# A change to a kernel

A Trainium2 kernel in raw Bass. Each change is traced through the code before it is run; then its result is given, and at the end why.

## The inputs

From the reference program:

~~~python
kernel_name = 'mk_metaformer_d4_conv_nhwc256_r4_afb31f'
~~~

The reference program's inputs, by name, type and shape:

~~~text
x: float32 [16, 16, 16, 64]
L0_conv_w1: float32 [64]
L0_conv_b1: float32 [1]
L0_conv_w2: float32 [64]
L0_conv_b2: float32 [1]
L0_conv_w3: float32 [64]
L0_conv_b3: float32 [1]
L0_ffn_attention_mask: float32 [8, 1, 1, 1024]
L0_ffn_wr: float32 [64, 1]
L0_ffn_br: float32 [1]
L0_ffn_w1: float32 [64, 256]
L0_ffn_b1: float32 [256]
L0_ffn_w2: float32 [256, 64]
L0_ffn_b2: float32 [64]
L1_conv_om_kernel: float32 [3, 3, 64, 27]
L1_conv_om_bias: float32 [27]
L1_conv_kernel: float32 [576, 64]
L1_conv_bias: float32 [64]
L1_ffn_gate_w: float32 [64, 8]
L1_ffn_gate_b: float32 [8]
L1_ffn_W1: float32 [8, 64, 128]
L1_ffn_b1: float32 [8, 128]
L1_ffn_W2: float32 [8, 128, 64]
L1_ffn_b2: float32 [8, 64]
L2_conv_W: float32 [64, 64]
L2_ffn_router_w: float32 [8, 64]
L2_ffn_w1: float32 [8, 64, 64]
L2_ffn_b1: float32 [8, 64]
L2_ffn_w2: float32 [8, 64, 64]
L2_ffn_b2: float32 [8, 64]
L3_conv_w: float32 [64, 64, 3, 3]
L3_conv_b: float32 [64]
L3_conv_u1: complex64 [64, 1, 1, 1]
L3_conv_u2: complex64 [1, 64, 1, 1]
L3_conv_u3: complex64 [1, 1, 3, 1]
L3_ffn_Wr: float32 [64, 8]
L3_ffn_br: float32 [8]
L3_ffn_ln_g: float32 [8, 64]
L3_ffn_ln_b: float32 [8, 64]
L3_ffn_W1: float32 [8, 64, 256]
L3_ffn_b1: float32 [8, 256]
L3_ffn_W2: float32 [8, 256, 64]
L3_ffn_b2: float32 [8, 64]
~~~

## The kernel

This version passes the check below. Parts that the changes do not touch are left out, as marked.

~~~python
from contextlib import ExitStack
import concourse.bass as bass
from concourse import mybir
F32 = mybir.dt.float32
F32R = mybir.dt.float32r
BF16 = mybir.dt.bfloat16
I32 = mybir.dt.int32
ALU = mybir.AluOpType
ACT = mybir.ActivationFunctionType
AX = mybir.AxisListType
P = 128
C = 64
IMG = 16
NT = 4
BLK = NT * P
PIX = IMG * IMG
E = 8
# ... lines 18 to 26 left out
MOE = {3: 8, 5: 4, 7: 16}
CHUNK0 = {1: 0, 3: 16, 5: 80, 7: 112}
MOE0 = {3: 0, 5: 8, 7: 16}
PAIRS = E // 2
PAIR0 = {3: 0, 5: 32, 7: 64}
STEP0 = {0: 0, 1: 4, 2: 8, 5: 16}
CREDIT = 2
PAIR_CREDIT = 4
def units_of(s):
    if s == 5:
        return [(c,) for c in range(MOE[s])]
    return [(c, c + 1) for c in range(0, MOE[s], 2)]
# ... lines 39 to 45 left out
def metaformer(nc, a, out):
    ctx = ExitStack()
    with ctx:
        def sb(name, shape, dt=F32):
            return ctx.enter_context(nc.sbuf_tensor(name, shape, dt))
        def sem(name):
            return ctx.enter_context(nc.semaphore(name))
        banks = ctx.enter_context(nc.psum_tensor("banks", [P, 8, 512], F32))
        bank = [banks[:, i, :] for i in range(8)]
# ... lines 55 to 57 left out
        VT = [sb(f"VT{u}", [C, BLK]) for u in range(2)]
        VS = [sb(f"VS{u}", [P, BLK], F32R) for u in range(2)]
# ... lines 60 to 81 left out
        before = sb("before", [P, 2, PIX])
# ... lines 83 to 100 left out
        Ex = view(scratch, 4 * BLK, (NT, PIX))
# ... lines 102 to 110 left out
        wrow = sb("wrow", [P, BLK])
# ... lines 112 to 116 left out
        tmp = sb("tmp", [P, NT, C])
        OMK = view(scratch, 0, (TAPS, 3 * TAPS))
        OMK_hi = sb("OMK_hi", [P, TAPS, 3 * TAPS], F32R)
        OMK_lo = sb("OMK_lo", [P, TAPS, 3 * TAPS], F32R)
        omb = sb("omb", [3 * TAPS, 1])
        omt = sb("omt", [3 * TAPS, BLK])
        KC = view(scratch, 256, (TAPS, C))
        KC_hi = sb("KC_hi", [P, TAPS * C], F32R)
        KC_lo = sb("KC_lo", [P, TAPS * C], F32R)
        kcb = sb("kcb", [P, 1])
        emask = sb("emask", [P, NT, TAPS])
        mask = sb("mask", [P, NT, TAPS])
        hats = sb("hats", [P, 2, NT * TAPS, IMG])
        rest = sb("rest", [P, 2, NT * TAPS, IMG])
        offs = sb("offs", [P, NT, 2 * TAPS])
        HB = [sb(f"HB{u}", [P, NT * TAPS, HAT], BF16) for u in range(2)]
        HT = sb("HT", [HAT, 2, 2, BLK], BF16)
        XR = sb("XR", [P, 3, BLK])
        S = view(scratch, 0, (3, 2, BLK))
        Z = [view(region, u * NT * TAPS * C, (NT, TAPS * C)) for u in range(2)]
        Wg = {3: sb("Wg3", [P, E]), 5: sb("Wg5", [P, E]), 7: sb("Wg7", [C, E])}
        bg = {3: sb("bg3", [P, E]), 7: sb("bg7", [P, E])}
        W1 = {1: view(region, 0, (2, P)), 3: view(region, 256, (E, P)), 5: view(region, 1280, (E // 2, P)),
              7: view(region, 1792, (2 * E, P))}
        W1_hi = {s: sb(f"W1_hi{s}", [P, W1[s].shape[1], P], F32R) for s in W1}
        W1_lo = {s: sb(f"W1_lo{s}", [P, W1[s].shape[1], P], F32R) for s in W1}
        W2 = {3: sb("W2_3", [P, E, C]), 5: sb("W2_5", [P, E // 2, 2 * C]), 7: sb("W2_7", [P, 2 * E, C])}
        b1 = {3: sb("b1_3", [P, E]), 5: sb("b1_5", [P, E // 2]), 7: sb("b1_7", [P, 2 * E])}
        b2 = {3: sb("b2_3", [P, PAIRS]), 5: sb("b2_5", [P, PAIRS]), 7: sb("b2_7", [P, PAIRS])}
        wgrow = sb("wgrow", [E, C])
        lng = sb("lng", [E, 2, C])
        lngT = sb("lngT", [P, 2, E])
        hid = view(scratch, 0, (4, BLK))
        lg = sb("lg", [P, NT, E])
        ex = sb("ex", [P, NT, E])
        mx = sb("mx", [P, NT])
        sc = sb("sc", [P, NT, E])
        oh1 = sb("oh1", [P, NT, E])
        oh2 = sb("oh2", [P, NT, E])
        l2 = sb("l2", [P, NT, E])
        zz = sb("zz", [P, NT])
        m2 = sb("m2", [P, NT])
        ex2 = sb("ex2", [P, NT])
        cwf = sb("cwf", [P, NT, E])
        cw = [sb(f"cw{u}", [P, NT, 2 * E], F32R) for u in range(2)]
        cwT = sb("cwT", [2 * E, BLK], F32R)
# ... lines 163 to 168 stand in the diff
        inv2 = [sb(f"inv2{u}", [P, NT]) for u in range(2)]
        relu = [view(region, 2 * BLK * u, (2, BLK)) for u in range(2)]
        sim = [view(region, 2 * BLK * (2 + u), (2, BLK)) for u in range(2)]
        tval = [sb(f"tval{u}", [P, NT, C]) for u in range(2)]
        Ko = sb("Ko", [C, C, TAPS])
        Ki = sb("Ki", [C, TAPS, C])
        Ki_hi = sb("Ki_hi", [P, TAPS, C], F32R)
        Ki_lo = sb("Ki_lo", [P, TAPS, C], F32R)
        c6b = sb("c6b", [P, C])
        ct = sb("ct", [C, BLK])
        ubc = sb("ubc", [P, 3, 2])
        va = sb("va", [C, 2])
        vb = sb("vb", [C, 2])
        vc = sb("vc", [P, 2, 3])
        dc = sb("dc", [P, 2, 2, 3])
        qv = sb("qv", [P, 2, TAPS])
        T1 = sb("T1", [C, 2, TAPS])
        U = sb("U", [C, 3, TAPS])
        msum = sb("msum", [P, 2 * TAPS + 4])
        Mm = sb("Mm", [P, 2, TAPS])
        cp = sb("cp", [P, 2, 2, TAPS])
        cs = sb("cs", [P, 2, TAPS])
        cs3 = sb("cs3", [P, 2, 3])
        sqv = sb("sqv", [P, 2, 2, 3])
        sq3 = sb("sq3", [P, 2, 3])
        bsq = sb("bsq", [C, 2])
        asq = sb("asq", [C, 2])
        au = sb("au", [C, 2])
        nsq = sb("nsq", [P, 4])
        nrm = sb("nrm", [P, 4])
        half = sb("half", [P, 4])
        minus1 = sb("minus1", [P, 1])
        scl = sb("scl", [P, 12])
        invsig = sb("invsig", [P, 1])
        x_loaded = sem("x_loaded")
        first_loaded = sem("first_loaded")
        w_loaded = sem("w_loaded")
        w2_zeroed = sem("w2_zeroed")
        vec_step = sem("vec_step")
        pool_step = sem("pool_step")
        consts_ready = sem("consts_ready")
        set_pe = sem("set_pe")
        set_vec = sem("set_vec")
        var_ready = sem("var_ready")
        rstd_ready = sem("rstd_ready")
        v_ready = sem("v_ready")
        v_turned = sem("v_turned")
        vt_ready = sem("vt_ready")
        var2_ready = sem("var2_ready")
        rstd2_ready = sem("rstd2_ready")
        xn_ready = sem("xn_ready")
        xn_turned = sem("xn_turned")
        xt_ready = sem("xt_ready")
        hi_ready = sem("hi_ready")
        vp_ready = sem("vp_ready")
        omt_psum = sem("omt_psum")
        omt_ready = sem("omt_ready")
        yt_ready = sem("yt_ready")
        y_turned = sem("y_turned")
        block_done = sem("block_done")
        a_rows = sem("a_rows")
        a_bias = sem("a_bias")
        a_exp = sem("a_exp")
        a_feat = sem("a_feat")
        a_gate = sem("a_gate")
        b_row = sem("b_row")
        h_psum = sem("h_psum")
        h_ready = sem("h_ready")
        l2_done = sem("l2_done")
        y_ready = sem("y_ready")
        logits_ready = sem("logits_ready")
        lg_ready = sem("lg_ready")
        ex_ready = sem("ex_ready")
        cw_ready = sem("cw_ready")
        cw_turned = sem("cw_turned")
        cwt_ready = sem("cwt_ready")
        wide_psum = sem("wide_psum")
# ... lines 246 to 251 stand in the diff
        dist_ready = sem("dist_ready")
        dist_abs = sem("dist_abs")
        hat_made = sem("hat_made")
        hb_ready = sem("hb_ready")
        hb_done = sem("hb_done")
        z_psum = sem("z_psum")
        z_copied = sem("z_copied")
        ht_psum = sem("ht_psum")
        ht_ready = sem("ht_ready")
        xr_psum = sem("xr_psum")
        xr_ready = sem("xr_ready")
        yr_psum = sem("yr_psum")
        s_ready = sem("s_ready")
        s_used = sem("s_used")
        e_psum = sem("e_psum")
        t_psum = sem("t_psum")
        relu_ready = sem("relu_ready")
        sim_ready = sem("sim_ready")
        tval_ready = sem("tval_ready")
        ch_req = sem("ch_req")
        ch_pe = sem("ch_pe")
        ch_act = sem("ch_act")
        sig_ready = sem("sig_ready")
        stored = sem("stored")
        x_v = a["x"].rearrange("b h w c -> (b h w) c").rearrange("(t p) c -> p t c", p=P)
        out_v = out.rearrange("b h w c -> (b h w) c").rearrange("(t p) c -> p t c", p=P)
        def row(ap):
            return ap.rearrange("(o n) -> o n", o=1)
        def col(ap):
            return ap.rearrange("(n o) -> n o", o=1)
        def bcast(ap, n):
            return row(ap).to_broadcast([n, ap.shape[0]])
        first_loads = [
            (gbias[:, 0:1], bcast(a["L0_conv_b1"], P)), (gbias[:, 1:2], bcast(a["L0_conv_b2"], P)),
            (gbias[:, 2:3], bcast(a["L0_conv_b3"], P)), (gbias[:, 3:4], bcast(a["L0_ffn_br"], P)),
            (Ko[:], a["L3_conv_w"].rearrange("o i h w -> o i (h w)")),
            (va[:], a["u1"]), (vb[:], a["u2"]),
            (ubc[:].rearrange("p h r -> p (h r)"), bcast(a["u3"].rearrange("h r -> (h r)"), P)),
        ]
        loads = [
            (W2b[:], a["L0_ffn_w2"].rearrange("(n p) c -> p n c", p=P)),
            (b1b[:], a["L0_ffn_b1"].rearrange("(n p) -> p n", p=P)), (b2b[:], row(a["L0_ffn_b2"])),
            (omb[:], col(a["L1_conv_om_bias"])),
            (bg[3][:], bcast(a["L1_ffn_gate_b"], P)),
            (W2[3][:], a["L1_ffn_W2"].rearrange("e h c -> h e c")),
            (b1[3][:], a["L1_ffn_b1"].rearrange("e h -> h e")),
# ... lines 298 to 339 left out
        def turned_hats(j):
            return bank[7][0:HAT, j * BLK // 2:(j + 1) * BLK // 2].bitcast(BF16)
# ... lines 342 to 357 left out
        def _(pool):
            steps = [0]
            def link(ins):
                steps[0] += 1
                ins.then_inc(pool_step, 1)
                pool.wait_ge(pool_step, steps[0])
# ... lines 364 to 479 left out
                add(nsq[:, 2:4], sums[:, :, 0], sums[:, :, 1])
                link(pool.tensor_tensor(nrm[:], nsq[:], half[:], ALU.pow))
                inverse(0, nrm[:, 0:1], None)
                inverse(1, nrm[:, 1:2], factor(0))
                mul(factor(3), factor(0), factor(1))
                mul(factor(4), factor(3), factor(0))
                inverse(5, nrm[:, 2:3], factor(4))
                mul(factor(6), factor(4), factor(5))
                mul(factor(7), factor(4), factor(6))
                inverse(8, nrm[:, 3:4], factor(7))
                mul(factor(9), factor(7), factor(8))
                mul(factor(10), factor(9), factor(6))
                pool.tensor_scalar(Mm[:].rearrange("p r k -> p (r k)"), msum[:, 0:2 * TAPS], factor(10), None, ALU.mult)
                pool.tensor_scalar(vc[:, 0], dc[:, 1, 0], factor(3), None, ALU.mult)
                pool.tensor_scalar(vc[:, 1], dc[:, 1, 1], factor(3), -1.0, ALU.mult, ALU.mult)
                link(pool.tensor_scalar(va[:], au[:], scl[0:C, 9:10], None, ALU.mult))
                pool.nop().then_inc(ch_req, 1)
            def rewind():
                pool.sem_clear(pool_step)
                steps[0] = 0
            pool.wait_ge(first_loaded, 16 * (2 + len(first_loads)))
            link(pool.tensor_scalar(vb[:, 1:2], vb[:, 1:2], -1.0, None, ALU.mult))
            link(pool.tensor_copy(vc[:], ubc[:].rearrange("p h r -> p r h")))
            pool.nop().then_inc(ch_req, 1)
            pool.wait_ge(ch_act, 2)
            link(pool.tensor_copy(Mm[:].rearrange("p r k -> p (r k)"), msum[:, 0:2 * TAPS]))
            rewind()
            def sigma():
                d_step()
                squares(1)
                link(pool.tensor_tensor(nrm[:, 0:1], nsq[:, 0:1], half[:, 0:1], ALU.pow))
                link(pool.tensor_scalar(factor(0), nrm[:, 0:1], 1e-12, None, ALU.add))
                link(pool.tensor_tensor(factor(1), nsq[:, 0:1], minus1[:], ALU.pow))
                pool.tensor_tensor(invsig[:], factor(0), factor(1), ALU.mult).then_inc(sig_ready, 1)
            def prep(b, s):
                if s == 8:
                    return
                pool.wait_ge(var_ready, b + (NB * s + 1))
                pool.tensor_tensor(rstd[:], vareps[:], neghalf[:], ALU.pow).then_inc(rstd_ready, 1)
                if s == 7:
                    pool.wait_ge(var2_ready, b + 1)
                    pool.tensor_tensor(rstd[:], vareps[:], neghalf[:], ALU.pow).then_inc(rstd2_ready, 1)
            def powers(m, s):
                pool.wait_ge(lg_ready, m + 1)
                if s == 3:
                    pool.tensor_tensor(ex[:].rearrange("p t e -> p (t e)"), euler[:],
# ... lines 526 to 531 stand in the diff
                    first_half = step is not None and (u == 0 or s == 2)
                    second_half = step is not None and (u == 1 or s == 2)
                    if s not in MOE and first_half:
                        seg1(step)
                    if s in (0, 1) and second_half:
                        seg3(step)
                    if u == 0:
                        prep(i * 2 + 2 - wrap, s_next)
                    elif not wrap:
                        prep(i * 2 + 3, s)
                    if s in MOE and first_half:
                        seg1(step)
                    if s in MOE and (u == 0 or not wrap):
# ... lines 545 to 550 stand in the diff
                        if not (s == 5 and wrap):
                            front()
                        rewind()
            prep(0, 0)
            for s in range(8):
                prep(1, s)
                if s == 0:
                    front()
                    rewind()
                if s in MOE:
                    powers(MOE0[s], s)
                if s == 6:
                    sigma()
                trips(pool, s, body)
        @block.scalar
        def _(act):
            def copy_turned(dst, ready):
                for h in range(2):
                    ins = act.activation(dst.rearrange("c (m h n) -> c m h n", m=2, h=2)[:, :, h, :],
                                         bank[6][h * C:(h + 1) * C, 0:2 * P].rearrange("c (m n) -> c m n", m=2), ACT.Copy)
                ins.then_inc(ready, 1)
            def pad(b, s, u):
                act.wait_ge(vt_ready, b + (NB * s + 1))
                act.activation(VP[u][:, :, 1:IMG + 1, 1:IMG + 1],
                               VS[u][:].rearrange("c (m y x) -> c m y x", m=2, y=IMG), ACT.Copy).then_inc(vp_ready, 1)
            def prep_router(b, s, u):
                act.wait_ge(v_turned, b + (NB * s + 1 + CREDIT))
                if s in (4, 7):
                    copy_turned(VT[u][:], vt_ready)
            def prep(b, s, u, padded=True, routed=False):
                if not routed:
                    prep_router(b, s, u)
                if s == 7:
                    act.wait_ge(xn_turned, b + 1)
                if s in SPLIT0:
                    copy_turned(VS[u][0:C], hi_ready)
                if s in PADDED and padded:
                    pad(b, s, u)
            def slot1(n):
                act.wait_ge(ch_pe, n * 3 + 3)
                act.activation(T1[:], bank[6][0:C, 256:256 + 2 * TAPS].rearrange("p (k r) -> p r k", r=2),
                               ACT.Copy).then_inc(ch_act, 1)
            def slot2(n):
                act.wait_ge(ch_pe, n * 3 + 4)
                v = bank[6][0:C, 256:256 + 2 * TAPS].rearrange("p (k r) -> p r k", r=2)
                act.activation(U[:, 0, :], v[:, 1, :], ACT.Copy, scale=-1.0)
                act.activation(U[:, 1:3, :], v, ACT.Copy).then_inc(ch_act, 1)
            def slot3(n):
                act.wait_ge(ch_pe, n * 3 + 5)
                act.activation(msum[:], bank[6][:, 280:280 + 2 * TAPS + 4], ACT.Copy).then_inc(ch_act, 1)
            def prep_ahead(i, u, s, s_next, wrap):
                if u == 0 and s_next < 8:
                    prep(i * 2 + 2 - wrap, s_next, 0)
                elif u == 1 and not wrap:
                    prep(i * 2 + 3, s, 1)
            def gate_stage(i, s, s_next, wrap):
                for u in range(2):
                    b = i * 2 + u
                    act.wait_ge(a_bias, b + 1)
                    for t in range(NT):
                        ins = act.activation(Ex[:, t, :], bank[2 * u][:, (t // 2) * PIX:(t // 2 + 1) * PIX], ACT.Exp,
                                             bias=ebias[:, t:t + 1], scale=x1[:, t:t + 1],
# ... lines 613 to 620 left out
            def hidden(i, u, s, c, func, bias):
                per = 2 if s == 1 else MOE[s]
# ... lines 623 to 657 left out
            def ht_out(g, slot, taps):
                act.wait_ge(ht_psum, g + 1)
                act.activation(HT[:, slot, 0:taps, :].rearrange("r k n -> r (k n)"),
                               bank[7][0:HAT, 0:taps * BLK // 2].bitcast(BF16), ACT.Copy).then_inc(ht_ready, 1)
# ... lines 662 to 681 left out
            def deform_stage(i, s, s_next, wrap):
                for u in range(2):
# ... lines 684 to 706 left out
                    elif not wrap:
# ... lines 708 to 729 left out
            def gelus(i, u, s, unit):
                per = MOE[s]
# ... lines 732 to 740 left out
            def wide_out(p, j):
                act.wait_ge(wide_psum, p + 1)
                act.wait_ge(pair_used, p + 1)
                act.activation(cwide[:, j, :], bank[4][:, :], ACT.Copy).then_inc(wide_copied, 1)
            def expert_start(s):
                gelus(0, 0, s, units_of(s)[0])
                prep(1, s, 1)
                cw_out(MOE0[s])
            def expert_stage(i, s, s_next, wrap):
                units = units_of(s)
                for u in range(2):
                    m = i * 2 + (MOE0[s] + u)
                    p = i * (2 * PAIRS) + (PAIR0[s] + u * PAIRS)
                    more = u == 0 or not wrap
                    for q, unit in enumerate(units):
# ... lines 756 to 760 left out
                        elif more:
# ... lines 762 to 766 left out
                        if s == 7 and more and not (wrap and u == 0) and q == 5:
                            prep_router(i * 2 + (u + 2), s, u)
                    if u == 0 and s_next < 8:
                        prep(i * 2 + 2 - wrap, s_next, 0, routed=(s == 7))
                    elif u == 1 and not wrap:
                        prep(i * 2 + 3, s, 1, routed=(s == 7))
                    if more:
                        cw_out(m + 1)
            def similarities(m, u):
                for j in range(2):
                    act.wait_ge(e_psum, m + (j + 1))
                    act.activation(relu[u][:, j, :], bank[2 * u + j][:, :], ACT.Relu).then_inc(relu_ready, 1)
                act.wait_ge(relu_ready, m + 2)
                act.activation(sim[u].rearrange("p m n -> p (m n)"), relu[u].rearrange("p m n -> p (m n)"),
                               ACT.Square).then_inc(sim_ready, 1)
            def attention_stage(i, s, s_next, wrap):
                for u in range(2):
                    if u == 0 or not wrap:
                        similarities(i * 4 + 2 * (u + 1), 1 - u)
                    prep_ahead(i, u, s, s_next, wrap)
            def conv_stage(i, s, s_next, wrap):
                for u in range(2):
                    prep_ahead(i, u, s, s_next, wrap)
            act.preload_act_table(ACT.Exp)
            slot2(-1)
            act.wait_ge(ch_pe, 2)
            act.activation(msum[:, 0:2 * TAPS], bank[6][:, 280:280 + 2 * TAPS], ACT.Copy).then_inc(ch_act, 1)
            prep(0, 0, 0)
            prep(1, 0, 1)
            trips(act, 0, gate_stage)
            act.preload_act_table(ACT.Gelu_apprx_tanh)
            prep(1, 1, 1)
            trips(act, 1, topk_stage)
            act.preload_act_table(ACT.Exp)
            deform_start(2)
            trips(act, 2, deform_stage)
            act.preload_act_table(ACT.Gelu)
            for s, stage in enumerate((expert_stage, attention_stage, expert_stage, conv_stage, expert_stage), 3):
                if s in MOE:
                    expert_start(s)
                else:
                    prep(1, s, 1)
                if s == 4:
                    similarities(0, 0)
                trips(act, s, stage)
        @block.tensor
        def _(pe):
            pe.sem_inc(v_turned, CREDIT)
            pe.sem_inc(l2_done, 4)
            pe.sem_inc(s_used, 3)
            pe.wait_ge(consts_ready, 2)
            pe.wait_ge(first_loaded, 16 * (2 + len(first_loads)))
            for k in range(TAPS):
                ins = pe.transpose(bank[k // 8][0:C, (k % 8) * C:(k % 8 + 1) * C], Ko[:, :, k], ident[0:C, 0:C])
            ins.then_inc(set_pe, 1)
            def later_weights():
                pe.wait_ge(w_loaded, 16 * len(loads))
                pe.transpose(bank[2][0:C, 0:E], wgrow[:], ident[0:E, 0:E])
                for j in range(2):
                    ins = pe.transpose(bank[2][0:C, E * (j + 1):E * (j + 2)], lng[:, j, :], ident[0:E, 0:E])
                ins.then_inc(set_pe, 1)
                pe.wait_ge(set_vec, 2)
                for c in range(MOE[7]):
                    ins = pe.matmul(bank[3][:, c:c + 1], W1[7][0:C, c, :], lngT[0:C, 1, c // 2:c // 2 + 1],
                                    start=True, stop=True)
                ins.then_inc(set_pe, 1)
                pe.wait_ge(set_vec, 3)
            def times(weights, vec):
                for k in range(TAPS):
                    ins = pe.matmul(bank[6][0:C, 256 + 2 * k:258 + 2 * k], weights(k), vec[:], start=True, stop=True)
                ins.then_inc(ch_pe, 1)
            def contract(vec):
                m = bank[6][:, 280:280 + 2 * TAPS]
                pe.matmul(m, vec[:, 0:1].to_broadcast([C, P]), U[:, 0:2, :].rearrange("p r k -> p (r k)"),
                          start=True, stop=False)
                pe.matmul(m, vec[:, 1:2].to_broadcast([C, P]), U[:, 1:3, :].rearrange("p r k -> p (r k)"),
                          start=False, stop=True).then_inc(ch_pe, 1)
            def slot1(n):
                pe.wait_ge(ch_req, n * 3 + 1)
                pe.matmul(bank[6][:, 276:277], ones[0:C, 0:P], ones[0:C, 0:1], start=True, stop=True)
                times(lambda k: Ko[:, :, k], va)
            def slot2(n):
                pe.wait_ge(ch_act, n * 3 + 3)
                pe.wait_ge(ch_req, n * 3 + 2)
                pe.matmul(bank[6][:, 298:300], ones[0:C, 0:P], bsq[:], start=True, stop=True)
                times(lambda k: Ki[:, k, :], vb)
            def slot3(n):
                pe.wait_ge(ch_act, n * 3 + 4)
                pe.wait_ge(ch_req, n * 3 + 3)
                pe.matmul(bank[6][:, 300:302], ones[0:C, 0:P], asq[:], start=True, stop=True)
                contract(au)
            pe.wait_ge(set_vec, 1)
            pe.wait_ge(ch_req, 1)
            times(lambda k: Ki[:, k, :], vb)
            pe.wait_ge(ch_act, 1)
            contract(va)
            pe.wait_ge(ch_act, 2)
            def turn_v(b, s, u):
# ... lines 865 to 884 left out
            def prep_ahead(part, i, u, s, s_next, wrap):
                if u == 0 and s_next < 8:
                    part(i * 2 + 2 - wrap, s_next, 0)
                elif u == 1 and not wrap:
# ... lines 889 to 1007 left out
            def deform_stage(i, s, s_next, wrap):
                for u in range(2):
# ... lines 1010 to 1020 left out
                    def tap(k):
# ... lines 1022 to 1026 left out
                        elif k % 2:
                            pe.wait_ge(s_ready, n + (k - 1 + 1 + 3))
                        elif k == 2:
# ... lines 1030 to 1066 left out
                    elif not wrap:
# ... lines 1068 to 1098 left out
                    if not wrap:
                        pe.wait_ge(vp_ready, b + 3)
                        pe.wait_ge(z_copied, z + NT)
                        offsets(u)
                        pe.wait_ge(omt_ready, b + 3)
                    pe.wait_ge(yt_ready, b + 1)
                    turn_output(bank[1][:, PIX:2 * PIX])
                    if not wrap:
                        turn_offsets()
            def logits(m, s, u):
                for t in range(NT):
                    v = VT[u][:, t * P:(t + 1) * P] if s == 7 else tokens(u, t)
                    ins = pe.matmul(bank[7][:, E * t:E * (t + 1)], v, Wg[s][:], start=True, stop=True)
                ins.then_inc(logits_ready, 1)
            def first(i, u, s, unit):
                per = MOE[s]
                for c in unit:
                    n = i * (2 * per) + (CHUNK0[s] + u * per + c)
                    w = weight_of(s, c)
                    pe.wait_ge(h_ready, n + 1)
                    exact(bank[c % 2][:, :], W1_hi[s][:, w, :], W1_lo[s][:, w, :], u % 2).then_inc(h_psum, 1)
            def second(i, u, s, q):
                per, units = MOE[s], units_of(s)
                unit = units[q]
                j = pair_of(s, unit[0])
                p = i * (2 * PAIRS) + (PAIR0[s] + u * PAIRS + j)
                opens = q == 0 or pair_of(s, units[q - 1][0]) != j
                closes = q + 1 == len(units) or pair_of(s, units[q + 1][0]) != j
                pe.wait_ge(h_ready, i * (2 * per) + (CHUNK0[s] + u * per + unit[-1] + 1 + CREDIT))
                if opens:
                    pe.wait_ge(pair_used, p + (PAIR_CREDIT - 1))
                for c in unit:
                    w = weight_of(s, c)
                    h = c % 2
                    y = bank[2 + j % 2][:, :] if s == 5 else bank[2 + j % 2][h * C:(h + 1) * C, :]
                    ins = pe.matmul(y, W2[s][:, w, :], hid[:, c % 4, :], start=opens, stop=closes, skip_group_check=True)
                    ins.then_inc(l2_done, 1)
            def turn_cw(m, p, u):
                pe.wait_ge(cw_ready, m + 1)
                pe.wait_ge(wide_copied, p + 1)
                for t in range(NT):
                    ins = pe.transpose(bank[4][0:2 * E, t * P:(t + 1) * P], cw[u][:, t, :].bitcast(F32), ident[:])
                ins.then_inc(cw_turned, 1)
            def widen(m, p, j):
                if j == 0:
                    pe.wait_ge(cwt_ready, m + 1)
# ... lines 1145 to 1157 stand in the diff
                    pe.wait_ge(xt_ready, 1)
                else:
                    pe.wait_ge(vt_ready, NB * s + 1)
                first(0, 0, s, units_of(s)[0])
                pe.wait_ge(vt_ready, NB * s + 1)
                logits(MOE0[s], s, 0)
                prep(1, s, 1)
                turn_cw(MOE0[s], PAIR0[s], 0)
            def expert_stage(i, s, s_next, wrap):
                units = units_of(s)
                for u in range(2):
                    b = i * 2 + u
                    m = b + MOE0[s]
                    p = i * (2 * PAIRS) + (PAIR0[s] + u * PAIRS)
                    more = u == 0 or not wrap
                    for q, unit in enumerate(units):
                        j = pair_of(s, unit[0])
                        if q == 0 or pair_of(s, units[q - 1][0]) != j:
                            widen(m, p + j, j)
                        if q + 1 < len(units):
                            first(i, u, s, units[q + 1])
                        elif more:
                            if s == 7:
                                pe.wait_ge(xt_ready, b + 2)
                            first(i, u + 1, s, units[0])
                        if q == 0 and more:
                            pe.wait_ge(vt_ready, b + (NB * s + 2))
                            pe.wait_ge(lg_ready, m + 1)
                            logits(m + 1, s, 1 - u)
                        second(i, u, s, q)
                        if s in STEP0 and q == 0:
                            if not more:
                                pe.wait_ge(vt_ready, NB * (s + 1) + 1)
                            (slot1 if u == 0 else slot3)(i + STEP0[s])
                        if s in STEP0 and u == 0 and q == 2:
                            slot2(i + STEP0[s])
                        if s == 7 and q == 5:
                            prep_ahead(turn_v, i, u, s, s_next, wrap)
                    if s in STEP0:
                        pe.wait_ge(ch_act, i * 3 + (3 * STEP0[s] + (4 if u == 0 else 5)))
                    if s != 7:
                        prep_ahead(turn_v, i, u, s, s_next, wrap)
# ... lines 1200 to 1206 stand in the diff
                                    start=True, stop=True)
                ins.then_inc(t_psum, 1)
                for t in range(NT):
                    m = t // 2
                    ins = pe.matmul(bank[2 * u + m][:, (t % 2) * PIX:(t % 2 + 1) * PIX], VT[u][:, t * P:(t + 1) * P],
                                    VT[u][:, m * PIX:(m + 1) * PIX], start=True, stop=True)
                    if t % 2:
                        ins.then_inc(e_psum, 1)
            def attention_start(s):
                attention_products(0)
                prep(1, s, 1)
            def attention_stage(i, s, s_next, wrap):
                for u in range(2):
                    b = i * 2 + u
                    if u == 0 or not wrap:
                        pe.wait_ge(vt_ready, b + (NB * s + 2))
                        pe.wait_ge(tval_ready, b + 1)
                        pe.wait_ge(relu_ready, i * 4 + (2 * u + 2))
                        attention_products(1 - u)
                    pe.wait_ge(block_done, b + (NB * s + 1))
                    pe.wait_ge(sim_ready, b + 1)
                    pe.wait_ge(tval_ready, b + 1)
                    for t in range(NT):
                        m = t // 2
                        for j in range(2):
                            o = j * PIX + (t % 2) * P
                            ins = pe.matmul(bank[4 + u][:, t * C:(t + 1) * C], sim[u][:, m, o:o + P], tval[u][:, 2 * m + j, :],
                                            start=(j == 0), stop=(j == 1))
                    ins.then_inc(y_ready, 1)
                    prep_ahead(prep, i, u, s, s_next, wrap)
            def conv_stage(i, s, s_next, wrap):
                for u in range(2):
                    b = i * 2 + u
                    pe.wait_ge(vp_ready, b + (NB + 1))
                    pe.wait_ge(block_done, b + (NB * s + 1))
                    for k in range(TAPS):
                        for j, kernel in enumerate((Ki_hi, Ki_lo)):
                            ins = pe.matmul(bank[4 + u][0:C, :], kernel[:, k, :], window(u, slice(0, 2), k),
                                            start=(k == 0 and j == 0), stop=(k == TAPS - 1 and j == 1))
                    ins.then_inc(y_ready, 1)
                    prep_ahead(prep, i, u, s, s_next, wrap)
                    pe.wait_ge(yt_ready, b + (NB + 1))
                    pe.matmul(bank[2 + u][:, PIX:PIX + 1], ones[0:C, 0:P], ones[0:C, 0:1], start=True, stop=True)
                    for t in range(NT):
                        ins = pe.transpose(bank[2 + u][:, t * C:(t + 1) * C], ct[:, t * P:(t + 1) * P], ident[0:C, 0:C])
                    ins.then_inc(y_turned, 1)
            prep(0, 0, 0)
            for s, stage in enumerate((gate_stage, topk_stage, deform_stage, expert_stage, attention_stage,
# ... lines 1255 to 1259 left out
                elif s in MOE:
                    expert_start(s)
                elif s == 0:
                    gate_start(s)
                elif s == 4:
# ... lines 1265 to 1271 left out
        def _(vec):
# ... lines 1273 to 1278 left out
            def link(ins):
                mark(ins)
                settle()
            def rewind():
                if steps[0]:
                    settle()
                vec.sem_clear(vec_step)
                steps[0] = 0
            vec.sem_inc(block_done, CREDIT)
            vec.sem_inc(h_ready, CREDIT)
            vec.sem_inc(pair_used, PAIR_CREDIT)
            vec.sem_inc(wide_copied, 1)
            vec.sem_inc(s_ready, 3)
# ... lines 1292 to 1297 left out
            mark(vec.tensor_tensor(fold[:], ident[:, 0:C], ident[:, C:P], ALU.add))
# ... lines 1299 to 1311 left out
            rewind()
            def later_weights():
# ... lines 1314 to 1334 left out
                mark(vec.tensor_tensor(b1[7][:], b1[7][:], bank[3][:, 0:MOE[7]], ALU.add))
# ... lines 1336 to 1342 left out
                rewind()
# ... lines 1344 to 1380 left out
            def ahead(part, i, u, s, s_next, wrap):
                if u == 0 and s_next < 8:
                    b, s2 = i * 2 + 2 - wrap, s_next
                elif u == 1 and not wrap:
# ... lines 1385 to 1393 left out
            def gate_stage(i, s, s_next, wrap):
                for u in range(2):
# ... lines 1396 to 1431 left out
                    rewind()
            def topk_stage(i, s, s_next, wrap):
                for u in range(2):
# ... lines 1435 to 1462 left out
                    rewind()
# ... lines 1464 to 1495 left out
            def products(n, k, p):
# ... lines 1497 to 1499 left out
                xr = XR[:, k % 3, :].rearrange("p (o n) -> p o n", o=1).to_broadcast([P, 2, BLK])
                vec.tensor_tensor(S[:, k % 3], pair(p), xr, ALU.mult).then_inc(s_ready, 1)
            def deform_start(s):
# ... lines 1503 to 1510 left out
                rewind()
            def deform_stage(i, s, s_next, wrap):
                for u in range(2):
# ... lines 1514 to 1548 left out
                    rewind()
# ... lines 1550 to 1573 left out
                link(vec.tensor_tensor(oh2[:], sc[:], wide(mx[:]), ALU.is_equal))
            def weigh(m, s, u):
                vec.wait_ge(ex_ready, m + 1)
                if s == 3:
                    mark(vec.tensor_reduce(zz[:], ex[:], AX.X, ALU.add))
                    link(vec.tensor_tensor(oh1[:], oh1[:], oh2[:], ALU.add))
                    mark(vec.reciprocal(zz[:], zz[:]))
                    link(vec.tensor_tensor(oh1[:], oh1[:], ex[:], ALU.mult))
                else:
                    mark(vec.tensor_scalar(zz[:], ex2[:], 1.0, None, ALU.add))
                    link(vec.tensor_tensor(oh2[:], oh2[:], wide(ex2[:]), ALU.mult))
                    mark(vec.reciprocal(zz[:], zz[:]))
                    link(vec.tensor_tensor(oh1[:], oh1[:], oh2[:], ALU.add))
                link(vec.tensor_tensor(cwf[:], oh1[:], wide(zz[:]), ALU.mult))
                link(vec.tensor_copy(cw[u][:, :, 0:E], cwf[:]))
                vec.tensor_tensor(cw[u][:, :, E:2 * E], cwf[:], cw[u][:, :, 0:E].bitcast(F32), ALU.subtract).then_inc(cw_ready, 1)
            def weight(i, j, s, u):
                per = MOE[s]
                last = max(c for c in range(per) if pair_of(s, c) == j)
                p = i * (2 * PAIRS) + (PAIR0[s] + u * PAIRS + j)
                vec.wait_ge(l2_done, i * (2 * per) + (CHUNK0[s] + u * per + last + 1 + 4))
                vec.wait_ge(wide_copied, p + 2)
                vec.scalar_tensor_tensor(weighted[:, u, j, :], bank[2 + j % 2][:, :], b2[s][:, j:j + 1], cwide[:, j, :],
                                         ALU.add, ALU.mult).then_inc(pair_used, 1)
            def expert_start(s):
                prep_stats(1, s)
                choose(MOE0[s], s)
                prep_norm(1, s, 1)
                weigh(MOE0[s], s, 0)
                prep_split(1, s, 1)
                rewind()
            def expert_stage(i, s, s_next, wrap):
                for u in range(2):
                    b = i * 2 + u
                    m = b + MOE0[s]
                    more = u == 0 or not wrap
                    ahead(prep_stats, i, u, s, s_next, wrap)
                    weight(i, 0, s, u)
                    if more:
                        choose(m + 1, s)
                    if s == 5:
                        link(vec.tensor_tensor(xblock(b), xblock(b), V[u][:], ALU.add))
                    weight(i, 1, s, u)
                    ahead(prep_norm, i, u, s, s_next, wrap)
                    weight(i, 2, s, u)
                    if more:
                        weigh(m + 1, s, 1 - u)
                    weight(i, 3, s, u)
                    ahead(prep_split, i, u, s, s_next, wrap)
                    vec.wait_ge(out_psum, m + 1)
                    vec.tensor_tensor(xblock(b), xblock(b), bank[5][:, 0:NT * C].rearrange("p (t c) -> p t c", t=NT),
                                      ALU.add).then_inc(block_done, 1)
                    rewind()
                    vec.wait_ge(block_done, b + (NB * s + 1 + CREDIT))
            def attention_values(b, u):
                link(vec.tensor_tensor(tmp[:], V[u][:], V[u][:], ALU.mult))
                link(vec.tensor_reduce(ssq[:], tmp[:], AX.X, ALU.add))
                link(vec.tensor_scalar(ssq[:], ssq[:], 1e-12, None, ALU.max))
                link(vec.reciprocal(inv2[u][:], ssq[:]))
                vec.wait_ge(t_psum, b + 1)
                vec.tensor_tensor(tval[u][:], bank[7][:, 256:512].rearrange("p (t c) -> p t c", t=NT), scale_of(u),
                                  ALU.mult).then_inc(tval_ready, 1)
            def scale_of(u):
                return inv2[u][:].rearrange("p (t o) -> p t o", o=1).to_broadcast([P, NT, C])
            def attention_stage(i, s, s_next, wrap):
                for u in range(2):
                    b = i * 2 + u
                    ahead(prep_stats, i, u, s, s_next, wrap)
                    if u == 0 or not wrap:
                        attention_values(b + 1, 1 - u)
                    ahead(prep_norm, i, u, s, s_next, wrap)
                    vec.wait_ge(y_ready, b + 1)
                    link(vec.tensor_tensor(tmp[:], bank[4 + u][:, 0:256].rearrange("p (t c) -> p t c", t=NT), scale_of(u), ALU.mult))
                    vec.tensor_tensor(xblock(b), xblock(b), tmp[:], ALU.add).then_inc(block_done, 1)
                    ahead(prep_split, i, u, s, s_next, wrap)
                    rewind()
                    vec.wait_ge(block_done, b + (NB * s + 1 + CREDIT))
            def conv_stage(i, s, s_next, wrap):
                for u in range(2):
                    b = i * 2 + u
                    ahead(prep_stats, i, u, s, s_next, wrap)
                    link(vec.tensor_tensor(tmp[:], xblock(b), c6b[:].rearrange("p (o c) -> p o c", o=1).to_broadcast([P, NT, C]),
                                           ALU.add))
                    ahead(prep_norm, i, u, s, s_next, wrap)
                    ahead(prep_split, i, u, s, s_next, wrap)
                    vec.wait_ge(y_ready, b + (NB + 1))
                    vec.tensor_copy(ct[:], bank[4 + u][0:C, :]).then_inc(yt_ready, 1)
                    vec.wait_ge(sig_ready, 1)
                    vec.wait_ge(y_turned, b + (NB + 1))
                    vec.scalar_tensor_tensor(xblock(b), bank[2 + u][:, 0:PIX].rearrange("p (t c) -> p t c", t=NT),
                                             invsig[:, 0:1], tmp[:], ALU.mult, ALU.add).then_inc(block_done, 1)
                    rewind()
                    vec.wait_ge(block_done, b + (NB * s + 1 + CREDIT))
            prep_stats(0, 0)
            prep_norm(0, 0, 0)
            prep_split(0, 0, 0)
            rewind()
            for s, stage in enumerate((gate_stage, topk_stage, deform_stage, expert_stage, attention_stage,
                                       expert_stage, conv_stage, expert_stage)):
                if s == 2:
                    deform_start(s)
                elif s in MOE:
                    expert_start(s)
                else:
# ... lines 1678 to 1684 left out
                    rewind()
# ... lines 1686 to 1708 left out
~~~

## The check

Each version is built for the chip and then run in the instruction-level simulator with its race detector on. The run must end, and the outputs must be finite and agree with the reference within bounds. A version can fail by a data race, a semaphore race, a deadlock, NaN or inf, wrong values, a read of memory that it has not written, or a refusal by the build. The simulator fills memory that was never written with NaN and refuses most reads of bytes that still belong to an earlier tile.

## Change 1, to the kernel above

~~~diff
--- before.py
+++ after.py
@@ -163,6 +163,7 @@
         select = sb("select", [2 * E, PAIRS, P], F32R)
         cwide = sb("cwide", [P, PAIRS, BLK])
         weighted = sb("weighted", [P, 2, PAIRS, BLK])
+        summed = sb("summed", [P, 2, BLK])
         fold = sb("fold", [P, C])
         We = sb("We", [C, C])
         ssq = sb("ssq", [P, NT])
@@ -246,6 +247,7 @@
         wide_copied = sem("wide_copied")
         pair_used = sem("pair_used")
         out_psum = sem("out_psum")
+        sum_ready = sem("sum_ready")
         om_ready = sem("om_ready")
         emask_ready = sem("emask_ready")
         hat_ready = sem("hat_ready")
@@ -526,6 +528,15 @@
                                        lg[:].rearrange("p t e -> p (t e)"), ALU.pow).then_inc(ex_ready, 1)
                 else:
                     pool.tensor_tensor(ex2[:], euler[:, 0:NT], m2[:], ALU.pow).then_inc(ex_ready, 1)
+            def sum_pairs(i, s, u):
+                p = i * (2 * PAIRS) + (PAIR0[s] + u * PAIRS + PAIR_CREDIT)
+                m = i * 2 + (MOE0[s] + u)
+                for h in range(2):
+                    pool.wait_ge(pair_used, p + 2 * (h + 1))
+                    if h == 0:
+                        pool.wait_ge(out_psum, m)
+                    link(pool.tensor_tensor(summed[:, h], weighted[:, u, 2 * h, :], weighted[:, u, 2 * h + 1, :], ALU.add))
+                pool.tensor_tensor(summed[:, 0], summed[:, 0], summed[:, 1], ALU.add).then_inc(sum_ready, 1)
             def body(i, s, s_next, wrap):
                 for u in range(2):
                     step = None if s not in STEP0 else i * 2 + (STEP0[s] + u) if s == 2 else i + STEP0[s]
@@ -545,6 +556,8 @@
                         powers(i * 2 + (MOE0[s] + u + 1), s)
                     if first_half:
                         seg2(step)
+                    if s in MOE:
+                        sum_pairs(i, s, u)
                     if s not in (0, 1) and second_half:
                         seg3(step)
                     if second_half:
@@ -1145,13 +1158,12 @@
                 else:
                     pe.wait_ge(wide_copied, p + 1)
                 pe.matmul(bank[4][:, :], select[:, j, :], cwT[:], start=True, stop=True).then_inc(wide_psum, 1)
-            def turn_back(b, p, s, u):
-                pe.wait_ge(pair_used, p + (PAIRS + PAIR_CREDIT))
+            def turn_back(b, m, s, u):
+                pe.wait_ge(sum_ready, m + 1)
                 pe.wait_ge(block_done, b + (NB * s + CREDIT))
                 for t in range(NT):
-                    for j in range(PAIRS):
-                        ins = pe.matmul(bank[5][:, t * C:(t + 1) * C], weighted[:, u, j, t * P:(t + 1) * P], fold[:],
-                                        start=(j == 0), stop=(j == PAIRS - 1))
+                    ins = pe.matmul(bank[5][:, t * C:(t + 1) * C], summed[:, 0, t * P:(t + 1) * P], fold[:],
+                                    start=True, stop=True)
                 ins.then_inc(out_psum, 1)
             def expert_start(s):
                 if s == 7:
@@ -1200,7 +1212,7 @@
                     prep_ahead(turn_xn, i, u, s, s_next, wrap)
                     if more:
                         turn_cw(m + 1, p + PAIRS, 1 - u)
-                    turn_back(b, p, s, u)
+                    turn_back(b, m, s, u)
             def attention_products(u):
                 for t in range(NT):
                     ins = pe.matmul(bank[7][:, 256 + t * C:256 + (t + 1) * C], VT[u][:, t * P:(t + 1) * P], We[:],
~~~

### Trace

1. Hunks in order.
   - Hunk 1 adds SBUF `summed` [128, 2, 512] F32, 4096 bytes per partition.
   - Hunk 2 adds semaphore `sum_ready`.
   - Hunk 3 adds Pool `sum_pairs`: waits on `pair_used` and `out_psum`, two linked adds from `weighted` into `summed`, one in-place add that increments `sum_ready`. The links use `pool_step`.
   - Hunk 4 calls it for s = 3, 5, 7, once per u, after `seg2`.
   - Hunk 5 makes `turn_back` wait on `sum_ready` and use one matmul per t, reading `summed[:, 0]`, into bank 5.
   - Hunk 6 passes m in place of p.

2. Operands. Both Pool adds take F32 SBUF inputs of shape [128, 512] and an F32 SBUF output; no PSUM operand appears, so the Trainium skill's ban on GpSimd in PSUM (the PSUM page) is kept. The matmul's stationary operand is F32 [128, 128], its moving operand `fold` F32 [128, 64], as before. With one matmul per t, `start=True, stop=True` opens and closes each group; four groups lie in disjoint 64-column ranges of bank 5, and none accumulates afterwards. The arithmetic is the same sum, since `fold` is applied linearly. The full space total cannot be formed, as many allocations are left out.

3. Does the wait on `pair_used` count correctly? Vector starts it with `PAIR_CREDIT` = 4, and each `weight` adds 1. For s=3, i=0, u=0: p = 0+0+0+4 = 4, so h=0 waits for 6 (pairs 0 and 1 done) and h=1 for 8 (all four). For u=1: p = 8, waits 10 and 12. For s=5, i=1, u=0: p = 8+32+4 = 44, waits 46 and 48, the base being 32+8 = 40 plus credit 4. Last at s=7, i=3, u=1: p = 24+64+4+4 = 96, final wait 100 = 96 pairs + 4. The counts agree.

4. Do `sum_ready` and `out_psum` agree? Eight blocks per expert stage: m runs 0..7, 8..15, 16..23. `pe.wait_ge(sum_ready, m + 1)` takes the sum of block m. `pool.wait_ge(out_psum, m)` needs m earlier `turn_back` calls, so the PE has finished reading `summed` for block m-1. For m=0 it passes at once with no reader. Vector reuses `weighted[:, u]` two blocks later, and before that it has passed `out_psum >= m+1`, which follows `sum_ready`, which follows the Pool reads, provided those reads are complete when the last add increments.

5. Can the new waits form a cycle? At s=3 Pool runs `prep`, `powers`, then `sum_pairs`. `prep` gives `rstd_ready`, which Vector would need in `prep_norm` before `weight(i, 2, ...)`; `powers` gives `ex_ready`, needed by `weigh` before `weight(i, 3, ...)`. Both stand ahead of the blocking sum. `choose` comes before `weight(i, 1, ...)`, so `lg_ready` does not depend on the sum. At s=5, PE's `slot1` and `slot2` run in u=0; `seg1` and `seg2` precede the sum. In u=1 PE runs `slot3` at q=0 and waits for `ch_req >= 3n+3`. The bodies of `seg1` and `seg2` are left out; the slot numbering suggests `seg2` issues that request, and it runs in u=0. No cycle is shown.

6. Now the links. `link` does `steps[0] += 1`, `ins.then_inc(pool_step, 1)`, `pool.wait_ge(pool_step, steps[0])`. The value waited for is a Python constant set when the body is traced; it carries no i. In a body that repeats, the semaphore must return to the matching value each trip, which is what `rewind` does: `pool.sem_clear(pool_step)` and `steps[0] = 0`.

7. Is `rewind` reached in each body that now links? It stands under `if second_half:`, and `second_half = step is not None and (u == 1 or s == 2)`. `step` is None when `s not in STEP0`, and `STEP0` has keys 0, 1, 2, 5. For s=5, u=1 it is reached. For s=3 and s=7 `step` is None, so no `rewind` runs for either u. Before the change those bodies held only `prep` and `powers`, whose printed operations increment `rstd_ready`, `rstd2_ready` or `ex_ready` and never link, so nothing had to be rewound.

8. Is the body repeated by a hardware loop? `trips` is left out. The printed form points to it: waits are written with i times a factor plus a grouped constant, the last trip carries a separate `wrap`, and both Pool and Vector clear their step semaphore inside bodies. Full Python unrolling would have made these clears needless, since `steps` would simply grow.

9. Run stage 3 that way. Stage 2 ends with `rewind`, so `pool_step` = 0 and `steps[0]` = 0. Tracing gives waits 1, 2 for u=0 and 3, 4 for u=1. Trip 0: each wait is exact and `pool_step` ends at 4. Trip 1, u=0: the h=0 add is issued, and its wait for 1 is met by the old 4. The h=1 add waits for 2, also already met. The final `tensor_tensor(summed[:, 0], summed[:, 0], summed[:, 1])` is then issued with no wait covering either producer.

10. Does another wait cover it? Between the two linked adds only `pair_used` intervenes, and that orders Vector's writes to `weighted`, not Pool's write to `summed`. After the h=1 add there is only the stale `pool_step` wait. The GPSIMD page says instruction completion does not hold back the next Pool instruction. It names a stale read where another core's partitions are read; here each core stays on its own 16 partitions, so real silicon may return right numbers. The code nevertheless links dependent Pool pairs, and the race detector works on semaphore order: a write to `summed[:, 1]` and its read, with nothing between, is an unordered pair.

11. Later effects. A peeled last trip would wait for 5..8 with the semaphore at 12, again stale. Stage 5 starts with `steps[0]` behind the true value, so its early links in `seg1` and `seg2` are unguarded too, and its `rewind` may clear while increments are pending, a semaphore race. All come after stage 3, trip 1. Stage 7 repeats the fault.

12. Weighing. The cross-engine counts close, the operands are legal, and no deadlock is shown. The certain fault, given a hardware loop, is met on the second trip of stage 3: stale `pool_step` waits leave the in-place final add unordered with the adds that produce `summed`. The later semaphore race and any unseen space limit rank below. The forecast is a data race on `summed`.

Verdict before the run: it fails with a data race (chance of passing: 12 in 100).

### Result

The version failed with a data race.

~~~text
RaceCondition: Single-core race (core 0)
READ(summed) without proper synchronization with prior op WRITE(summed) which is Pool instruction #1021, but this READ is only synchronized with Pool instructions through #1020.
Prior Instruction I-1303 :  PL TensorTensor wait:S[out_psum]>=R[Pool_tmp_1287] out=[dt.float32@summed_set:[[1024, 128], [1, 512]]] in=[dt.float32@weighted_set:[[4096, 128], [1, 512]], dt.float32@weighted_set+512:[[4096, 128], [1, 512]]] op=AluOpType.add  update:S[pool_step]++1
Current Instruction I-1310 :  PL TensorTensor wait:S[pool_step]>=2 out=[dt.float32@summed_set:[[1024, 128], [1, 512]]] in=[dt.float32@summed_set:[[1024, 128], [1, 512]], dt.float32@summed_set+512:[[1024, 128], [1, 512]]] op=AluOpType.add  update:S[sum_ready]++1
~~~

## Trying a fix

Step 9 found this: I-1303 is the h=0 add, Pool instruction #1021; I-1310 is the final add, whose stale pool_step>=2 leaves Pool synchronized only through #1020. Stages 3 and 7 need a rewind per body; stage 7 also needs one after sigma(), whose links offset its first constants.

~~~diff
--- before.py
+++ after.py
@@ -559,4 +559,6 @@
                     if s in MOE:
                         sum_pairs(i, s, u)
+                        if s != 5:
+                            rewind()
                     if s not in (0, 1) and second_half:
                         seg3(step)
@@ -575,4 +577,5 @@
                 if s == 6:
                     sigma()
+                    rewind()
                 trips(pool, s, body)
         @block.scalar
~~~

Each block of stages 3 and 7 now starts with pool_step at 0 and waits for 1 and 2, so both sums are complete before the final add. Every clear follows a waited link, so no increment is pending. Clearing after sigma() prevents a deadlock on the second trip of stage 7. Stage 5 keeps its own rewind. The remaining risks are the pair_used wait in the middle of a block and left-out code; both look small. Chance of passing: 86 in 100.

The patched version passed the check.

The pass confirms that with both `rewind()` calls the links hold in the simulator; the patched version was not run on a chip. It does not prove either call alone, and the deadlock forecast without the one after `sigma()` was not run. The patch cures the fault and keeps the whole change; it adds clears but no wait. One `rewind()` after `sum_pairs` at `u == 1` should also do in stages 3 and 7.

## Why change 1 failed

A `link` orders two Pool instructions only while its trace-time constant matches the live count in `pool_step`. Before the change the bodies of stages 3 and 7 held no `link`, so they needed no `rewind`.

Chip harm is not settled. Both adds start at the same partition, so each core reads its own writes, and the stale read that the Trainium skill (GPSIMD Engine Reference) describes is of partitions that a different core wrote.

The trace in hindsight. Steps 6, 7 and 9 decided it and hold. Recounting gives the same `pair_used` waits: 6 and 8 at the start, 46 and 48 in the middle, 100 at the end.

Step 8 inferred the hardware loop with `trips` left out; the register in the message's wait on `out_psum` supports it. Step 10 singled out `summed[:, 1]`, while the message names the write to `summed[:, 0]`; the step covers both adds. Step 5 leaned on the unprinted `seg1` and `seg2`.

The later semaphore race of step 11 was not run. The patched version removes its source, since stage 3 now ends each `u` with the count cleared. The trace did not consider the links of `sigma`, which leave a count before stage 7 enters its loop.

To carry over. When a change adds the first linked instructions to a looped body whose waits are trace-time constants, check that the live count at the start of every trip equals the count from which the constants were traced. Here a reset in the body and a count of zero before the loop give that.
